# A change to a kernel

A Trainium2 kernel in Tile for eight cores. Each change is traced through the code before it is run; then its result is given, and at the end why.

## The reference

~~~python
import numpy as np
import jax
import jax.numpy as jnp
def _softmax(x, axis=-1):
    return jax.nn.softmax(x, axis=axis)
def _gelu(x):
    return jax.nn.gelu(x, approximate=True)
def _silu(x):
    return jax.nn.silu(x)
def _sigmoid(x):
    return jax.nn.sigmoid(x)
def _layernorm(x, axis=-1, eps=1e-05):
    m = jnp.mean(x, axis=axis, keepdims=True)
    v = jnp.var(x, axis=axis, keepdims=True)
    return (x - m) / jnp.sqrt(v + eps)
def _scatter_add(tgt, idx, src, axis=0):
    return tgt.at[idx].add(src)
def _segment_sum(src, seg, n):
    return jax.ops.segment_sum(src, seg, n)
kernel_name = 'mk_xattn_ffn_d1_seqx_r4_f427bd'
def setup_float32(seed: int=0):
    np.random.seed(seed)
    _w = jnp.asarray
    def _rec_inputs():
        import jax
        import jax.numpy as jnp
        _rk = jax.random.key(0)
        x = -0.0002928 + 1 * jax.random.normal(jax.random.fold_in(_rk, 1), (16, 128, 256), jnp.float32)
        _lenS = 128 - jax.random.randint(jax.random.fold_in(_rk, 7), (16,), 0, max(1, 128 // 4) + 1, jnp.int32)
        _lenS2 = 128 - jax.random.randint(jax.random.fold_in(_rk, 8), (16,), 0, max(1, 128 // 4) + 1, jnp.int32)
        _ctx_1024P = jax.random.normal(jax.random.fold_in(_rk, 11), (16, 16, 256), jnp.float32)
        _ctx_1024c = jax.random.dirichlet(jax.random.fold_in(_rk, 511), 0.3 * jnp.ones((16,), jnp.float32), (16, 128))
        _ctx_1024t = jnp.einsum('bsk,bkd->bsd', _ctx_1024c, _ctx_1024P)
        _ctx_1024t = _ctx_1024t * jax.lax.rsqrt(jnp.mean(jnp.square(_ctx_1024t)) + 1e-12) * 0.953939
        ctx_1024 = -1.39393e-06 + 0.999914 * (_ctx_1024t + 0.3 * jax.random.normal(jax.random.fold_in(_rk, 611), (16, 128, 256), jnp.float32))
        return (x, ctx_1024)
    x, ctx_1024 = _rec_inputs()
    def _L0_xattn_setup():
        import jax, jax.numpy as jnp
        import numpy as np
        EMBED = 256
        HEADS = 16
        HIDDEN = 256
        HEAD_DIM = EMBED // HEADS
        key = jax.random.key(0)
        ks = jax.random.split(key, 9)
        s = 1.0 / np.sqrt(HIDDEN)
        return {'q': jax.random.normal(ks[0], (2, 512, HIDDEN), jnp.float32), 'k': jax.random.normal(ks[1], (2, 512, HIDDEN), jnp.float32), 'v': jax.random.normal(ks[2], (2, 512, HIDDEN), jnp.float32), 'wq': jax.random.normal(ks[3], (HIDDEN, EMBED), jnp.float32) * s, 'bq': jax.random.normal(ks[4], (EMBED,), jnp.float32) * s, 'wk': jax.random.normal(ks[5], (HIDDEN, EMBED), jnp.float32) * s, 'bk': jax.random.normal(ks[6], (EMBED,), jnp.float32) * s, 'wv': jax.random.normal(ks[7], (HIDDEN, EMBED), jnp.float32) * s, 'bv': jax.random.normal(ks[8], (EMBED,), jnp.float32) * s}
    _L0_xattn_all = _L0_xattn_setup()
    _L0_xattn_in = {k: v for k, v in _L0_xattn_all.items() if k in ('wq', 'bq', 'wk', 'bk', 'wv', 'bv')}
    del _L0_xattn_all
    def _L0_ffn_setup():
        import jax, jax.numpy as jnp
        import numpy as np
        N_EMBED = 256
        FFN_HIDDEN = 1024
        NUM_EXPERTS = 8
        TOP_K = 2
        key = jax.random.key(0)
        ks = jax.random.split(key, 8)
        d, f, E = (N_EMBED, FFN_HIDDEN, NUM_EXPERTS)
        s_d = 1.0 / np.sqrt(d)
        s_f = 1.0 / np.sqrt(f)
        return {'x': jax.random.normal(ks[0], (2, 512, d), dtype=jnp.float32), 'Wg': jax.random.uniform(ks[1], (d, E), jnp.float32, -s_d, s_d), 'bg': jax.random.uniform(ks[2], (E,), jnp.float32, -s_d, s_d), 'W1': jax.random.uniform(ks[3], (E, d, f), jnp.float32, -s_d, s_d), 'b1': jax.random.uniform(ks[4], (E, f), jnp.float32, -s_d, s_d), 'W2': jax.random.uniform(ks[5], (E, f, d), jnp.float32, -s_f, s_f), 'b2': jax.random.uniform(ks[6], (E, d), jnp.float32, -s_f, s_f)}
    _L0_ffn_all = _L0_ffn_setup()
    _L0_ffn_in = {k: v for k, v in _L0_ffn_all.items() if k in ('Wg', 'bg', 'W1', 'b1', 'W2', 'b2')}
    del _L0_ffn_all
    return {'x': x, 'ctx_1024': ctx_1024, 'L0_xattn_wq': _L0_xattn_in['wq'], 'L0_xattn_bq': _L0_xattn_in['bq'], 'L0_xattn_wk': _L0_xattn_in['wk'], 'L0_xattn_bk': _L0_xattn_in['bk'], 'L0_xattn_wv': _L0_xattn_in['wv'], 'L0_xattn_bv': _L0_xattn_in['bv'], 'L0_ffn_Wg': _L0_ffn_in['Wg'], 'L0_ffn_bg': _L0_ffn_in['bg'], 'L0_ffn_W1': _L0_ffn_in['W1'], 'L0_ffn_b1': _L0_ffn_in['b1'], 'L0_ffn_W2': _L0_ffn_in['W2'], 'L0_ffn_b2': _L0_ffn_in['b2']}
def reference_float32(x, ctx_1024, L0_xattn_wq, L0_xattn_bq, L0_xattn_wk, L0_xattn_bk, L0_xattn_wv, L0_xattn_bv, L0_ffn_Wg, L0_ffn_bg, L0_ffn_W1, L0_ffn_b1, L0_ffn_W2, L0_ffn_b2):
    import jax
    import jax.numpy as jnp
    def _L0_xattn_ref(q, k, v, wq, bq, wk, bk, wv, bv):
        import jax, jax.numpy as jnp
        import numpy as np
        EMBED = 256
        HEADS = 16
        HIDDEN = 256
        HEAD_DIM = EMBED // HEADS
        B = q.shape[0]
        def split_heads(x):
            return x.reshape(B, -1, HEADS, HEAD_DIM).transpose(0, 2, 1, 3)
        qh = split_heads(q @ wq + bq)
        kh = split_heads(k @ wk + bk)
        vh = split_heads(v @ wv + bv)
        scale = 1.0 / np.sqrt(HEAD_DIM).astype(np.float32)
        scores = jnp.einsum('bhqd,bhkd->bhqk', qh, kh) * scale
        probs = jax.nn.softmax(scores, axis=-1)
        out = jnp.einsum('bhqk,bhkd->bhqd', probs, vh)
        return out.transpose(0, 2, 1, 3).reshape(B, -1, EMBED)
    def _L0_ffn_ref(x, Wg, bg, W1, b1, W2, b2):
        import jax, jax.numpy as jnp
        import numpy as np
        N_EMBED = 256
        FFN_HIDDEN = 1024
        NUM_EXPERTS = 8
        TOP_K = 2
        gate_scores = jax.nn.softmax(x @ Wg + bg, axis=-1)
        topk_scores, topk_idx = jax.lax.top_k(gate_scores, TOP_K)
        topk_scores = topk_scores / (jnp.sum(topk_scores, axis=-1, keepdims=True) + 1e-08)
        onehot = jax.nn.one_hot(topk_idx, NUM_EXPERTS, dtype=x.dtype)
        combine_w = jnp.einsum('bsk,bske->bse', topk_scores, onehot)
        output = jnp.zeros_like(x)
        for e in range(NUM_EXPERTS):
            h = jax.nn.gelu(x @ W1[e] + b1[e])
            y = h @ W2[e] + b2[e]
            output = output + y * combine_w[..., e:e + 1]
        return output
    x = x + _L0_xattn_ref(_layernorm(x, axis=-1), ctx_1024, ctx_1024, L0_xattn_wq, L0_xattn_bq, L0_xattn_wk, L0_xattn_bk, L0_xattn_wv, L0_xattn_bv)
    x = x + _L0_ffn_ref(_layernorm(x, axis=-1), L0_ffn_Wg, L0_ffn_bg, L0_ffn_W1, L0_ffn_b1, L0_ffn_W2, L0_ffn_b2)
    return x
_drawn_inputs = setup_float32
def setup_float32(seed=0):
    import zlib
    import numpy as np
    out = dict(_drawn_inputs(seed))
    spreads = {}
    factors = {'L0_xattn_bq': 3.251, 'L0_xattn_bk': 8.0, 'L0_ffn_b1': 6.962, 'L0_ffn_b2': 4.934}
    for name, (base, spread) in spreads.items():
        noise = np.random.default_rng([zlib.crc32(name.encode()), seed]).standard_normal(out[name].shape)
        drawn = base * np.exp(spread * noise) if base else spread * noise
        out[name] = jnp.asarray(drawn.astype(out[name].dtype))
    for name, factor in factors.items():
        out[name] = (out[name] * factor).astype(out[name].dtype)
    return out
def setup_inputs():
    return {k: jnp.asarray(v).astype(jnp.bfloat16) for k, v in setup_float32(0).items()}
def reference(**inputs):
    out = reference_float32(**{k: v.astype(jnp.float32) for k, v in inputs.items()})
    return jax.tree.map(lambda v: v.astype(jnp.bfloat16), out)
~~~

## The kernel

This version passes the check below. Parts that the changes do not touch are left out, as marked.

~~~python
import contextlib
import concourse.bass as bass
import concourse.tile as tile
from concourse import dve_ops
from concourse import mybir
from concourse.libnrt import (
    PhysicalAddress,
    get_dma_mask_from_physical,
    logical_to_physical_core_id,
)
F32 = mybir.dt.float32
BF16 = mybir.dt.bfloat16
I32 = mybir.dt.int32
U32 = mybir.dt.uint32
ALU = mybir.AluOpType
ACT = mybir.ActivationFunctionType
AX = mybir.AxisListType
ENG = mybir.EngineType
NE = 8
WIN = 256
def input_shard_spec():
    cores = ("core_a", "core_b", "hbm")
    return {"x": (cores, None, None), "ctx_1024": (cores, None, None)}
def kernel(tc, ins, outs):
    nc = tc.nc
    out = outs[0]
    x_d, ctx_d = ins["x"], ins["ctx_1024"]
    nosync = mybir.DependencyInfo(
        mybir.DependencyClass.NoSync, mybir.DependencyReason.DATA
    )
    def after(inst, dep):
        tc.add_manual_dep(inst.ins, dep.ins.name, nosync, reason="shape register")
    with contextlib.ExitStack() as st:
# ... lines 34 to 36 left out
        def sb(shape, dt, name):
            return cst.tile(shape, dt, name=name)
        def tmp(shape, name, dt=F32):
            return wrk.tile(shape, dt, name=name)
        kpn = "(k p) n -> p k n"
        x_sb = sb([128, 2, 256], BF16, "x_sb")
        nc.sync.dma_start(x_sb[:], x_d[:, :, :].rearrange("b t d -> t b d"))
        c_sb = sb([128, 2, 256], BF16, "c_sb")
        nc.scalar.dma_start(c_sb[:], ctx_d[:, :, :].rearrange("b t d -> t b d"))
        wkn = sb([128, 2, 256], BF16, "wkn")
        nc.sync.dma_start(wkn[:], ins["L0_xattn_wk"][:, :].rearrange(kpn, p=128))
        wqn = sb([128, 2, 256], BF16, "wqn")
        nc.scalar.dma_start(wqn[:], ins["L0_xattn_wq"][:, :].rearrange(kpn, p=128))
        nc.scalar.preload_act_table(ACT.Exp)
        wv = sb([128, 2, 256], BF16, "wv")
        nc.sync.dma_start(wv[:], ins["L0_xattn_wv"][:, :].rearrange(kpn, p=128))
        bv_b = sb([128, 256], BF16, "bv_b")
        nc.sync.dma_start(bv_b[:], ins["L0_xattn_bv"][:].partition_broadcast(128))
        wg_bf = sb([128, 2, 8], BF16, "wg_bf")
        nc.scalar.dma_start(wg_bf[:], ins["L0_ffn_Wg"][:, :].rearrange(kpn, p=128))
        bg_b = sb([128, 8], BF16, "bg_b")
        nc.sync.dma_start(bg_b[:], ins["L0_ffn_bg"][:].partition_broadcast(128))
        b1n = sb([128, 128], BF16, "b1n")
        nc.scalar.dma_start(
            b1n[0:64, :], ins["L0_ffn_b1"][:, :].rearrange("e (a p) -> (e a) p", p=128)
        )
        w1 = [sb([128, 2, 1024], BF16, f"w1_{e}") for e in range(NE)]
        w2 = [sb([128, 8, 256], BF16, f"w2_{e}") for e in range(NE)]
        for e in range(NE):
            nc.sync.dma_start(w1[e][:], ins["L0_ffn_W1"][e, :, :].rearrange(kpn, p=128))
        for e in range(NE):
            nc.sync.dma_start(w2[e][:], ins["L0_ffn_W2"][e, :, :].rearrange(kpn, p=128))
        ident = sb([128, 128], BF16, "ident")
        nc.gpsimd.memset(ident[:], 0.0)
        nc.gpsimd.affine_select(
            out=ident[:], in_=ident[:], compare_op=ALU.not_equal, fill=1.0, base=0,
            pattern=[[-1, 128]], channel_multiplier=1,
        )
        bqrow = sb([128, 16, 32], BF16, "bqrow")
        nc.vector.memset(bqrow[:], 0.0)
        nc.gpsimd.dma_start(
            bqrow[0:1, :, 0:16], ins["L0_xattn_bq"][:].rearrange("(o h d) -> o h d", o=1, d=16)
        )
        warm_w = sb([128, 512], BF16, "warm_w")
        nc.vector.memset(warm_w[:], 0.5)
        mhalf = sb([128, 2], F32, "mhalf")
        nc.gpsimd.memset(mhalf[:], -0.5)
        wk = sb([128, 2, 16, 32], BF16, "wk")
        wq = sb([128, 2, 16, 32], BF16, "wq")
# ... lines 86 to 90 left out
        for b in range(2):
            nc.vector.memset(negm[b][0][:], 0.0)
            nc.gpsimd.memset(negm[b][1][:], 0.0)
        kc = sb([1, 4], I32, "kc")
        for i, v in enumerate((1, WIN, 2, 4)):
            nc.gpsimd.memset(kc[0:1, i:i + 1], v)
        v_sb = sb([128, 2, 16, 17], BF16, "v_sb")
        nc.gpsimd.memset(v_sb[:, :, :, 16:17], 1.0)
        selm = sb([128, 4, 4], BF16, "selm")
        nc.gpsimd.memset(selm[:], 0.0)
        nc.gpsimd.affine_select(
            out=selm[:], in_=selm[:], compare_op=ALU.not_equal, fill=1.0, base=0,
            pattern=[[-32, 4], [-1, 4]], channel_multiplier=1,
        )
        x1 = sb([128, 2, 256], F32, "x1")
        cT = sb([128, 2, 256], BF16, "cT")
        xT = sb([128, 2, 256], BF16, "xT")
# ... lines 108 to 111 left out
        pT = sb([128, 2, 4, 4, 128], BF16, "pT")
        x1T = sb([128, 2, 2, 128], F32, "x1T")
        x2 = sb([128, 2, 256], BF16, "x2")
        lg = sb([128, 2, 8], F32, "lg")
        mask = sb([128, 2, 8], F32, "mask")
        b1T = sb([128, 64], BF16, "b1T")
        m2 = sb([128, 2, 2, 8], BF16, "m2")
        rk = sb([128, 2, 8], F32, "rk")
        nb = sb([128, 2], F32, "nb")
        mx = sb([128, 2, 8], F32, "mx")
        mi = sb([128, 2, 8], U32, "mi")
        wgc = sb([128, 2, 8], F32, "wgc")
        hv = "p k (h d) -> p k h d"
        def bs(b):
            return slice(b * 128, (b + 1) * 128)
        def loads(ap, eng, lo, hi):
            _, vals = nc.values_load_multi_w_load_instructions(
                ap, engines=[eng], min_val=lo, max_val=hi,
                skip_runtime_bounds_check_because="token counts of 256 tokens",
            )
            return vals
        with tc.psum_pool(name="pa", bufs=1, reuse_waits="tile") as pa:
            def bank(i, dt=F32):
                n = 512 if dt == F32 else 1024
                return pa.tile([128, n], dt, name=f"bank{i}", tag=f"k{i}", bufs=1)
            def keep_busy(tile_, n, heads=16):
                for _ in range(n):
                    nc.tensor.matmul(
                        tile_[:, 0:heads * 32], lhsT=warm_w[:, 0:128], rhs=warm_w[:, 0:heads * 32],
                        start=True, stop=True,
                    )
# ... lines 143 to 148 left out
            def stats(b):
                nc.vector.bn_aggr(mva[:, b, :], s6[b][:])
                nc.vector.tensor_scalar(
                    vea[:, b:b + 1], mva[:, b, 1:2], 1e-5, None, op0=ALU.add
                )
                return nc.gpsimd.tensor_tensor(
                    rsa[:, b:b + 1], vea[:, b:b + 1], mhalf[:, 0:1], op=ALU.pow
                )
            def normed(b):
                nc.vector.tensor_scalar(
                    xn[:, b, :], x_sb[:, b, :], mva[:, b, 0:1], rsa[:, b:b + 1],
                    op0=ALU.subtract, op1=ALU.mult,
                )
# ... lines 162 to 168 left out
            def later(inst):
                after(inst, pow1)
            identf = sb([128, 128], F32, "identf")
# ... lines 172 to 209 left out
            def proj(w, g, k):
                return w[:, k, 4 * g:4 * g + 4, :].rearrange("p h d -> p (h d)")
            def keys(b, ps, groups):
                for g in groups:
                    for k in range(2):
                        nc.tensor.matmul(
                            ps[:, g * 128:(g + 1) * 128], lhsT=proj(wk, g, k), rhs=cT[:, k, bs(b)],
                            start=k == 0, stop=k == 1,
                        )
            def flip(b, i):
                tp = bank(i, BF16)
                for k in range(2):
                    nc.tensor.transpose(
                        tp[:, k * 128:(k + 1) * 128], xn[:, b, k * 128:(k + 1) * 128], ident[:]
                    )
                nc.vector.tensor_copy(
                    xT[:, :, bs(b)], tp[:, 0:256].rearrange("p (k n) -> p k n", k=2)
                )
# ... lines 228 to 240 left out
            def scores(b, tags, warm=0):
                sbk = [bank(t) for t in tags]
                keep_busy(sbk[0], warm)
                for g in range(4):
                    for j in range(4):
                        r = slice(32 * j, 32 * j + 16)
                        nc.tensor.matmul(
                            sbk[j][:, g * 128:(g + 1) * 128], lhsT=qT[r, b, g, :], rhs=kT[r, b, g, :],
                            start=True, stop=True,
                        )
                return sbk
            def maxes(b, p, sbk):
                for j in (2 * p, 2 * p + 1):
                    nc.vector.tensor_reduce(
                        negm[b][p][:, j, 0:4], sbk[j][:].rearrange("p (g n) -> p g n", g=4),
                        axis=AX.X, op=ALU.max, negate=True,
                    )
            def flip_max(b, p, i, copy):
                tp = bank(i, BF16)
                nc.tensor.transpose(
                    tp[:, 0:128], negm[b][p][:].rearrange("p a c -> p (a c)"), ident[:]
                )
                r = slice(64 * p, 64 * p + 64)
                copy(mT[r, b, :], tp[r, 0:128])
            def shifted(b, p, tbk, groups):
                for g in groups:
                    for i in range(2):
                        j = 2 * p + i
                        r = slice(32 * j, 32 * j + 16)
                        rr = slice(32 * j, 32 * j + 32)
                        o = tbk[i][:, g * 128:(g + 1) * 128]
                        nc.tensor.matmul(
                            o, lhsT=selm[rr, j, g:g + 1].to_broadcast([32, 128]), rhs=mT[rr, b, :],
                            start=True, stop=False,
                        )
                        nc.tensor.matmul(
                            o, lhsT=kT[r, b, g, :], rhs=qT[r, b, g, :], start=False, stop=True
                        )
            def exp(b, p, i, tbk):
                nc.scalar.activation(
                    pT[:, b, 2 * p + i, :, :], tbk[i][:].rearrange("p (g n) -> p g n", g=4), ACT.Exp
                )
            def values(b, po, js):
                pov = po[:, 0:272].rearrange("p (h d) -> p h d", h=16)
                for j in js:
                    for g in range(4):
                        nc.tensor.matmul(
                            pov[:, 4 * g + j, :], lhsT=pT[:, b, j, g, :],
                            rhs=v_sb[:, b, 4 * g + j, :], start=True, stop=True,
                        )
                return pov.rearrange("p (g j) d -> p g j d", j=4)
            mvf = sb([128, 2, 2], F32, "mvf")
            rsf = sb([128, 2], F32, "rsf")
            at = [tmp([128, 4, 4, 16], f"at{b}") for b in range(2)]
            f6 = [tmp([128, 6 * (b + 1)], f"fs{b}") for b in range(2)]
            ve = [tmp([128, 1], f"fve{b}") for b in range(2)]
            rd = [tmp([128, 4, 4], f"rd{b}") for b in range(2)]
            def attended(b, pov, js):
                pv = pov[:, :, js, :]
                r = rd[b][:, :, js]
                yield nc.vector.reciprocal(r, pv[:, :, :, 16])
                n = js.stop - js.start
                a_ = at[b][:, :, js, :]
                yield nc.vector.tensor_tensor(
                    a_, pv[:, :, :, 0:16], r[:, :, :, None].to_broadcast([128, 4, n, 16]),
                    op=ALU.mult,
                )
                gj = "p (g j d) -> p g j d"
                yield nc.vector.tensor_tensor(
                    x1[:, b, :].rearrange(gj, g=4, j=4)[:, :, js, :], a_,
                    xb[:, b, :].rearrange(gj, g=4, j=4)[:, :, js, :], op=ALU.add,
                )
            def moments(b):
                if b == 0:
                    yield nc.vector.bn_stats(f6[b][:], x1[:, b, :])
                yield nc.vector.bn_aggr(mvf[:, b, :], f6[b][:])
                v = nc.vector.tensor_scalar(ve[b][:], mvf[:, b, 1:2], 1e-5, None, op0=ALU.add)
                nc.gpsimd.tensor_tensor(rsf[:, b:b + 1], ve[b][:], mhalf[:, 0:1], op=ALU.pow)
                yield v
            def gate_flip(b, i):
                xp = bank(i)
                for k in range(2):
                    nc.tensor.transpose(
                        xp[:, k * 128:(k + 1) * 128], x1[:, b, k * 128:(k + 1) * 128], identf[:]
                    )
                (nc.scalar.copy if b else nc.vector.tensor_copy)(
                    x1T[:, b, :, :], xp[:, 0:256].rearrange("p (k n) -> p k n", k=2)
                )
            def gate_mm(b, i):
                gp_ = bank(i)
                for k in range(2):
                    nc.tensor.matmul(
                        gp_[:, 0:8], lhsT=x1T[:, b, k, :], rhs=wgc[:, k, :],
                        start=k == 0, stop=k == 1,
                    )
                return gp_
            def top2(b, gp_):
                yield nc.vector.scalar_tensor_tensor(
                    lg[:, b, :], in0=gp_[:, 0:8], scalar=rsf[:, b:b + 1], in1=bg_b[:],
                    op0=ALU.mult, op1=ALU.add,
                )
                yield nc.vector.max(mx[:, b, :], lg[:, b, :])
                yield nc.vector.max_index(mi[:, b, :], mx[:, b, :], lg[:, b, :])
                yield nc.vector.tensor_tensor(
                    m2[:, b, :, :], mi[:, b, 0:2][:, :, None].to_broadcast([128, 2, 8]),
                    io8[:, None, :].to_broadcast([128, 2, 8]), op=ALU.is_equal,
                )
                yield nc.vector.tensor_tensor(
                    mask[:, b, :], m2[:, b, 0, :], m2[:, b, 1, :], op=ALU.add
                )
            def norm2(b):
                nc.vector.scalar_tensor_tensor(
                    nb[:, b:b + 1], in0=mvf[:, b, 0:1], scalar=-1.0, in1=rsf[:, b:b + 1],
                    op0=ALU.mult, op1=ALU.mult,
                )
                nc.scalar.activation(
                    x2[:, b, :], x1[:, b, :], ACT.Identity, bias=nb[:, b:b + 1],
                    scale=rsf[:, b:b + 1],
                )
            def rank(o, m, b, start, stop):
                for i in range(2):
                    nc.tensor.matmul(
                        o, lhsT=m[:], rhs=m2[:, b, i, :], start=start and i == 0,
                        stop=stop and i == 1,
                    )
            def run(*gens):
                gens = list(gens)
                while gens:
                    for g in list(gens):
                        if next(g, None) is None:
                            gens.remove(g)
            def windows(e):
                for b in range(2):
                    window(b, e)
            def window(b, e, raw=None):
                n = 128 * (b + 1)
                if raw is None:
                    nc.vector.tensor_scalar(
                        pm[:, b, e, 0:n], io1[:, 0:n], rk[:, b, e:e + 1], None, op0=ALU.is_equal
                    )
                else:
                    nc.vector.tensor_scalar(
                        pm[:, b, e, 0:n], io1[:, 0:n], raw[:, e:e + 1], mask[:, b, e:e + 1],
                        op0=ALU.is_equal, op1=ALU.mult,
                    )
            keep_busy(wb, 1)
            ps = bank(2)
            keys(0, ps, [0, 1])
            flip(0, 3)
            keys(0, ps, [2, 3])
            nc.scalar.copy(kT[:, 0, :, :], ps[:].rearrange("p (g n) -> p g n", g=4))
            normed(1)
            queries(0, 0)
            flip(1, 5)
            ps = bank(4)
            keys(1, ps, range(4))
            nc.scalar.copy(kT[:, 1, :, :], ps[:].rearrange("p (g n) -> p g n", g=4))
            vps = bank(6)
            def v_mm(b):
                for k in range(2):
                    nc.tensor.matmul(
                        vps[:, b * 256:(b + 1) * 256], lhsT=cT[:, k, bs(b)],
                        rhs=wv[:, k, :], start=k == 0, stop=k == 1,
                    )
            v_mm(0)
            s0 = scores(0, [2, 3, 5, 7])
            v_mm(1)
            nc.scalar.copy(
                v_sb[:, :, :, 0:16], vps[:].rearrange("p (b h d) -> p b h d", b=2, h=16)
            )
            queries(1, 1)
            maxes(0, 0, s0)
            maxes(0, 1, s0)
            keep_busy(bank(0), 1)
            flip_max(0, 0, 2, nc.scalar.copy)
            s1 = scores(1, [0, 4, 1, 6])
            maxes(1, 0, s1)
            maxes(1, 1, s1)
            t0a = [bank(2), bank(3)]
            shifted(0, 0, t0a, range(4))
            flip_max(0, 1, 5, nc.scalar.copy)
            wb = bank(7)
            keep_busy(wb, 1)
            exp(0, 0, 0, t0a)
            t0b = [bank(5), bank(7)]
            shifted(0, 1, t0b, range(4))
            exp(0, 0, 1, t0a)
            flip_max(1, 0, 0, nc.scalar.copy)
            wb = bank(4)
            keep_busy(wb, 2)
            po0 = bank(2)
            v0 = values(0, po0, [0])
            t1a = [bank(0), bank(4)]
            shifted(1, 0, t1a, range(4))
            for i in range(2):
                exp(0, 1, i, t0b)
            flip_max(1, 1, 1, nc.vector.tensor_copy)
            values(0, po0, [1])
            for i in range(2):
                exp(1, 0, i, t1a)
            po0b = bank(3)
            v0b = values(0, po0b, [2, 3])
            wgm = po0b[:, 504:512]
            for k in range(2):
                nc.tensor.matmul(
                    wgm, lhsT=ones[:], rhs=wg_bf[:, k, :], start=k == 0, stop=k == 1
                )
            t1b = [bank(1), bank(6)]
            shifted(1, 1, t1b, range(4))
            for i in range(2):
                exp(1, 1, i, t1b)
            nc.scalar.preload_act_table(ACT.Gelu_apprx_tanh)
            wb = bank(7)
            po1 = bank(5)
            v1 = values(1, po1, [0])
            keep_busy(wb, 1)
            values(1, po1, [1])
            run(attended(0, v0, slice(0, 2)))
            run(attended(0, v0b, slice(2, 4)))
            for k in range(2):
                nc.vector.scalar_tensor_tensor(
                    wgc[:, k, :], in0=wgm, scalar=-1.0 / 256, in1=wg_bf[:, k, :],
                    op0=ALU.mult, op1=ALU.add,
                )
            mom0 = moments(0)
            run(attended(1, v1, slice(0, 2)), mom0)
            x1j = x1[:, 1, :].rearrange("p (g j d) -> p g j d", g=4, j=4)
            keep_busy(wb, 1)
            gate_flip(0, 2)
            keep_busy(wb, 1)
            po1b = bank(0)
            v1b = values(1, po1b, [2])
            keep_busy(wb, 1)
            values(1, po1b, [3])
            nc.vector.bn_stats(f6[1][:, 0:6], x1j[:, :, 0:2, :])
            run(attended(1, v1b, slice(2, 4)))
            nc.vector.bn_stats(f6[1][:, 6:12], x1j[:, :, 2:4, :])
            keep_busy(wb, 1)
            g0 = gate_mm(0, 5)
            keep_busy(wb, 2)
            run(moments(1), top2(0, g0))
            gate_flip(1, 1)
            keep_busy(wb, 2)
            norm2(0)
            b1p = bank(0, BF16)
            nc.tensor.transpose(b1p[:, 0:128], b1n[:], ident[:])
            nc.scalar.copy(b1T[:], b1p[:, 0:64])
            g1 = gate_mm(1, 6)
            one_pe = loads(kc[0:1, 0:1], ENG.PE, 1, 256)[0]
            one_x, win_x, two_x, four_x = loads(kc[0:1, :], ENG.Activation, 1, 256)
            rk0p = bank(2)
            rank(rk0p[:, 0:8], utri, 0, True, True)
            cntp = bank(3)
            rank(cntp[:, 0:8], ones, 0, True, False)
            rk1p = bank(4)
            rank(rk1p[:, 0:8], ones, 0, True, False)
            keep_busy(wb, 3)
            t2 = top2(1, g1)
            next(t2)
            nc.vector.tensor_tensor(rk[:, 0, :], rk0p[:, 0:8], mask[:, 0, :], op=ALU.mult)
            next(t2)
            norm2(1)
            next(t2)
            window(0, 0)
            next(t2)
            next(t2)
            rank(cntp[:, 0:8], ones, 1, False, True)
            rank(rk1p[:, 0:8], utri, 1, False, True)
            ex = tmp([128, 2, 8], "ex")
            nc.vector.tensor_tensor(
                ex[:], lg[:], mx[:, :, 0:1].to_broadcast([128, 2, 8]), op=ALU.subtract
            )
            th = tmp([128, 2, 8], "th")
# ... lines 514 to 516 left out
            window(1, 0, rk1p)
            nc.vector.tensor_tensor(rk[:, 1, :], rk1p[:, 0:8], mask[:, 1, :], op=ALU.mult)
            window(0, 1)
            window(1, 1)
# ... lines 521 to 526 left out
        ) as cc, tc.psum_pool(name="pf", bufs=1, reuse_waits="tile") as pf:
# ... lines 528 to 530 left out
            yl = [sb([128, 512 + WIN], BF16, f"yl{i}") for i in range(2)]
            last = slice(256, 512)
            yps = [pf.tile([128, 2, WIN], F32, name=f"yps{i}", tag=f"yp{i}", bufs=1) for i in range(2)]
            for i in range(2):
                nc.tensor.matmul(
                    yps[i][:].rearrange("p a n -> p (a n)"), lhsT=ident[:],
                    rhs=warm_w[:], start=True, stop=True,
                )
            pe_sh = [nc.tensor.shape_register(e) for e in range(NE)]
            pe_bc = [nc.tensor.shape_register(8 + e) for e in range(NE)]
            ac_x = [nc.scalar.shape_register(e) for e in range(NE)]
            ac_h = [nc.scalar.shape_register(8 + e) for e in range(NE)]
# ... lines 543 to 549 left out
            def dve_shapes(e):
                m = nc.vector.move_shape(
                    [dv_h[e], dv_b[e], dv_h[e + 1], dv_b[e + 1]],
                    [
                        [(1, cnt_dve[e]), (WIN, 4)], [(0, cnt_dve[e]), (1, 4)],
                        [(1, cnt_dve[e + 1]), (WIN, 4)], [(0, cnt_dve[e + 1]), (1, 4)],
                    ],
                )
                mv_dv[e] = mv_dv[e + 1] = m
            def set_shapes(e):
                m = nc.tensor.move_shape(
                    [pe_sh[e], pe_bc[e], pe_sh[e + 1], pe_bc[e + 1]],
                    [
                        [(one_pe, cnt_pe[e])], [(0, cnt_pe[e])],
                        [(one_pe, cnt_pe[e + 1])], [(0, cnt_pe[e + 1])],
                    ],
                )
                mv_pe.extend([m, m])
                m = nc.scalar.move_shape(
                    [ac_x[e], ac_h[e], ac_x[e + 1], ac_h[e + 1]],
                    [
                        [(one_x, cnt_act[e]), (win_x, two_x)], [(one_x, cnt_act[e]), (win_x, four_x)],
                        [(one_x, cnt_act[e + 1]), (win_x, two_x)],
                        [(one_x, cnt_act[e + 1]), (win_x, four_x)],
                    ],
                )
                mv_x.extend([m, m])
            def gather(e):
                xg = pf.tile([128, 2, WIN], F32, name="xg", tag="one", bufs=2)
                for dk in range(2):
                    for b in range(2):
                        m = nc.tensor.matmul(
                            xg[:, dk, :].shape_from_register(pe_sh[e]),
                            lhsT=x2[:, b, dk * 128:(dk + 1) * 128],
                            rhs=pm[:, b, e, :].shape_from_register(pe_sh[e]),
                            start=b == 0, stop=b == 1,
                        )
                        after(m, mv_pe[e])
                a = nc.scalar.activation(
                    xe[e][:].shape_from_register(ac_x[e]), xg[:].shape_from_register(ac_x[e]), ACT.Copy
                )
                after(a, mv_x[e])
            def gelu(e, lo, src):
                a = nc.scalar.activation(
                    h[e][:, lo:lo + 4, :].shape_from_register(ac_h[e]),
                    src.shape_from_register(ac_h[e]), ACT.Gelu_apprx_tanh,
                )
                after(a, mv_x[e])
            def layer1(e):
                for hf in range(2):
                    hp = pf.tile([128, 4, WIN], F32, name="hp", tag="two", bufs=2)
                    lo = 4 * hf
                    for i in range(4):
# ... lines 603 to 612 left out
                        for k in range(2):
                            m = nc.tensor.matmul(
                                hp[:, i, :].shape_from_register(pe_sh[e]),
                                lhsT=w1[e][:, k, fb * 128:(fb + 1) * 128],
# ... lines 617 to 634 left out
            def y_of(e, db):
                return yps[db][:, e % 2, :] if e < NE - 1 else y7[db][:]
            def layer2(e):
                for db in range(2):
                    for fb in range(8):
                        m = nc.tensor.matmul(
                            y_of(e, db).shape_from_register(pe_sh[e]),
                            lhsT=w2[e][:, fb, db * 128:(db + 1) * 128],
# ... lines 643 to 646 left out
                if e < 2:
                    nc.scalar.copy(ys[0][:, bass.ds(off_act[e], WIN)], y_of(e, 0))
                else:
                    nc.vector.tensor_copy(
                        (ys, yl)[e == NE - 1][0][:, bass.ds(off_dve[e], WIN)], y_of(e, 0)
                    )
            def layer2_out(e):
                nc.scalar.copy((ys, yl)[e == NE - 1][1][:, bass.ds(off_act[e], WIN)], y_of(e, 1))
            V = nc.vector
            cw = sb([128, 2, 8], F32, "cw")
            ps_ = tmp([128, 2, 8], "posm")
            ph, pt = tmp([128, 2], "ph"), tmp([128, 2], "pt")
            pc = tmp([128, 2, 2], "pc")
            phl = sb([128, 2, 2, 512], BF16, "phl")
            dx = tmp([128, 2, 8], "dx")
            zs, es, rdn = tmp([128, 2], "zs"), tmp([128, 2], "es"), tmp([128, 2], "rdn")
            em, ch = tmp([128, 2, 8], "em"), tmp([128, 2, 8], "ch")
            chs, cts = tmp([128, 2], "chs"), tmp([128, 2], "cts")
            cum = tmp([128, 8], "cum")
            def wide(ap):
                return ap[:, :, None].to_broadcast([128, 2, 8])
            def one_hots(b, i):
                V.tensor_scalar(
                    phl[:, b, i, :], ios[:], pc[:, b, i:i + 1], None, op0=ALU.is_equal
                )
            xh = sb([128, 256], BF16, "xh")
            xl = sb([128, 256], BF16, "xl")
            nc.gpsimd.tensor_copy(xh[:], x1[:, 1, :])
            nc.gpsimd.tensor_tensor(xl[:], x1[:, 1, :], xh[:], op=ALU.subtract)
            set_shapes(0)
            gather(0)
            gather(1)
            cnt_pe += loads(ci[0:1, 2:8], ENG.PE, 1, 256)
            cnt_act += loads(ci[0:1, 2:8], ENG.Activation, 1, 256)
            V.tensor_tensor_scan(cum[:], ones[:, 0:8], cnt[:], 0.0, op0=ALU.mult, op1=ALU.add)
            V.tensor_scalar(dx[:], th[:], -1.0, 1.0, op0=ALU.mult, op1=ALU.add)
            V.tensor_tensor(off[:], cum[:], cnt[:], op=ALU.subtract)
            windows(3)
            V.tensor_copy(ci[0:1, 8:16], off[0:1, :])
            V.reciprocal(dx[:], dx[:])
            V.tensor_tensor(
                ps_[:], rk[:], off[:, None, :].to_broadcast([128, 2, 8]), op=ALU.add
            )
            windows(4)
            layer1(0)
            set_shapes(2)
            gather(2)
            off_act = loads(ci[0:1, 8:16], ENG.Activation, 0, 512)
            V.scalar_tensor_tensor(
                ex[:], in0=th[:], scalar=1.0, in1=dx[:], op0=ALU.add, op1=ALU.mult
            )
            V.tensor_tensor(ps_[:], ps_[:], mask[:], op=ALU.mult)
            windows(5)
            off_dve = (None, None) + tuple(loads(ci[0:1, 10:16], ENG.DVE, 0, 512))
            cnt_dve = (None,) * 3 + tuple(loads(ci[0:1, 3:8], ENG.DVE, 1, 256))
            V.tensor_reduce(zs[:], ex[:], axis=AX.X, op=ALU.add)
            V.tensor_reduce(ph[:], ps_[:], axis=AX.X, op=ALU.max)
            V.tensor_tensor(em[:], ex[:], mask[:], op=ALU.mult)
            V.tensor_reduce(pt[:], ps_[:], axis=AX.X, op=ALU.add)
            V.tensor_scalar(pc[:, :, 0], ph[:], -257.0, None, op0=ALU.add)
            V.tensor_reduce(es[:], em[:], axis=AX.X, op=ALU.add)
            V.scalar_tensor_tensor(
                pc[:, :, 1], in0=pt[:], scalar=-257.0, in1=ph[:], op0=ALU.add, op1=ALU.subtract
            )
            windows(6)
# ... lines 712 to 716 left out
            V.scalar_tensor_tensor(
                es[:], in0=zs[:], scalar=1e-8, in1=es[:], op0=ALU.mult, op1=ALU.add
            )
            V.tensor_tensor(ch[:], ps_[:], wide(ph), op=ALU.is_equal)
            windows(7)
            V.reciprocal(rdn[:], es[:])
            one_hots(0, 0)
            V.tensor_tensor(cw[:], em[:], wide(rdn), op=ALU.mult)
            one_hots(0, 1)
            V.tensor_tensor(ch[:], ch[:], cw[:], op=ALU.mult)
            V.tensor_reduce(cts[:], cw[:], axis=AX.X, op=ALU.add)
            V.tensor_reduce(chs[:], ch[:], axis=AX.X, op=ALU.add)
            nc.gpsimd.tensor_copy(cwb[:, :, 0:8], cw[:])
            layer1(2)
            set_shapes(6)
# ... lines 732 to 736 left out
            one_hots(1, 1)
            V.tensor_tensor(tci[:, :, 1, 1], cts[:], chs[:], op=ALU.subtract)
            dve_shapes(3)
            layer1(3)
            gather(5)
            tcp = pf.tile([128, 4, 2], F32, name="tcp", tag="one", bufs=2)
# ... lines 743 to 755 left out
            cTp = pf.tile([128, 2, 128], BF16, name="cTp", tag="one", bufs=2)
# ... lines 757 to 770 left out
            def weights(s):
                nc.vector.tensor_scalar(
                    sm[:, s, :], io1[:], tcs[:, s, 0:1], tcs[:, s, 1:2],
                    op0=ALU.is_equal, op1=ALU.mult,
                )
            layer1(6)
# ... lines 777 to 787 left out
            y7 = [pf.tile([128, WIN], F32, name=f"y7{db}", tag="one", bufs=2) for db in range(2)]
            for db in range(2):
                nc.tensor.matmul(
                    y7[db][:], lhsT=ident[:], rhs=warm_w[:, 0:WIN], start=True, stop=True
                )
            layer2(7)
            layer2_out(7)
            o_sb = [sb([128, 256], BF16, f"o_sb{b}") for b in range(2)]
            acc = [pf.tile([128, 256], F32, name=f"acc{b}", tag=f"yp{b}", bufs=1) for b in range(2)]
            ysl = sb([128, 4, 256], BF16, "ysl")
            def put(b, lhsT, rhs, start=False, stop=False):
                nc.tensor.matmul(acc[b][:], lhsT=lhsT, rhs=rhs, start=start, stop=stop)
            def slots(t, tiles):
                for i, s in enumerate(tiles):
                    for db in range(2):
                        nc.tensor.transpose(
                            t[:, i, db, :], (ys, yl)[s > 1][db][:, s * 128:(s + 1) * 128], ident[:]
                        )
            def combine(b, tiles, stop=False):
                for s in tiles:
                    put(b, sm[:, s, b * 128:(b + 1) * 128], ysl[:, s, :], stop=stop and s == tiles[-1])
            tp = pf.tile([128, 2, 2, 128], BF16, name="tp", tag="two", bufs=2)
# ... lines 810 to 812 left out
            )
            for b in range(2):
                put(b, cwT[:, b, :], b2t[:], start=True)
            put(1, ident[:], xh[:])
            put(1, ident[:], xl[:])
            for s in (2, 3):
                tp = pf.tile(
                    [128, 2, 2, 128], BF16, name="tp", tag="two" if s == 2 else "one", bufs=2
                )
                slots(tp, [s])
                (nc.vector.tensor_copy if s == 3 else nc.scalar.copy)(
                    ysl[:, s, :].rearrange("p (d n) -> p d n", d=2), tp[:, 0, :, :]
                )
            combine(0, [0, 1])
            combine(1, [0, 1])
            combine(0, [2, 3], stop=True)
            combine(1, [2, 3], stop=True)
            ov = out[:, :, :].rearrange("(r b) t d -> b t r d", b=2)
            nc.vector.tensor_tensor(o_sb[0][:], acc[0][:], x1[:, 0, :], op=ALU.add)
            nc.scalar.copy(o_sb[1][:], acc[1][:])
            for arm in tc.SwitchCoreId([ENG.Pool, ENG.SP, ENG.Activation]):
                rank = arm.logical % 8
                root = logical_to_physical_core_id(
                    arm.logical - rank, arm.node_id_4, trn_type="TRN2"
                )
                me = arm.pa.phys
                if rank == 0:
                    cc.wait_entry_barrier(synchronizes=[t[:] for t in every])
                    for b in range(2):
                        nc.sync.dma_start(ov[b, :, 0, :], o_sb[b][:])
                    for r in range(1, 8):
                        p = logical_to_physical_core_id(
                            arm.logical + r, arm.node_id_4, trn_type="TRN2"
                        )
                        inc = bin(get_dma_mask_from_physical(p, root)).count("1")
                        t = every[r - 1]
                        cc.wait_inc(cc.sems[r - 1], 2 * inc, acquire=[t[:]])
                        q = (nc.gpsimd, nc.sync, nc.scalar)[r % 3]
                        q.dma_start(ov[:, :, r, :].rearrange("b t d -> t b d"), t[:])
                else:
                    pa_ = PhysicalAddress.from_phys(root, node_id=arm.node_id_4)
                    for b in range(2):
                        cc.remote_dma(
                            every[rank - 1][:, b, :], o_sb[b][:], remote_sem=cc.sems[rank - 1],
                            pid=pa_.pnc, routing_id=pa_.rid,
                            dma_engine_mask=get_dma_mask_from_physical(me, root),
                        )
~~~

## The check

Each version is built for the chip and then run in the instruction-level simulator with its race detector on. The run must end, and the outputs must be finite and agree with the reference within bounds. A version can fail by a data race, a semaphore race, a deadlock, NaN or inf, wrong values, a read of memory that it has not written, or a refusal by the build. The simulator fills memory that was never written with NaN and refuses most reads of bytes that still belong to an earlier tile. Tile gives a tile its slot at its first write; tiles of one tag take their slots in the order in which the code first writes them, while other ready work may be reordered; a deadlock over slots is found when the kernel is built.

## Change 1, to the kernel above

~~~diff
--- before.py
+++ after.py
@@ -1,4 +1,5 @@
 import contextlib
+import itertools
 import concourse.bass as bass
 import concourse.tile as tile
 from concourse import dve_ops
@@ -53,7 +54,11 @@
         bv_b = sb([128, 256], BF16, "bv_b")
         nc.sync.dma_start(bv_b[:], ins["L0_xattn_bv"][:].partition_broadcast(128))
         wg_bf = sb([128, 2, 8], BF16, "wg_bf")
-        nc.scalar.dma_start(wg_bf[:], ins["L0_ffn_Wg"][:, :].rearrange(kpn, p=128))
+        for k in range(2):
+            nc.scalar.dma_start(
+                wg_bf[:, k, :],
+                ins["L0_ffn_Wg"][:, :].rearrange("(g k q) n -> k g q n", g=4, k=2)[k],
+            )
         bg_b = sb([128, 8], BF16, "bg_b")
         nc.sync.dma_start(bg_b[:], ins["L0_ffn_bg"][:].partition_broadcast(128))
         b1n = sb([128, 128], BF16, "b1n")
@@ -307,7 +312,7 @@
                 )
                 gj = "p (g j d) -> p g j d"
                 yield nc.vector.tensor_tensor(
-                    x1[:, b, :].rearrange(gj, g=4, j=4)[:, :, js, :], a_,
+                    x1[:, b, 64 * js.start:64 * js.stop].rearrange(gj, g=4, j=n), a_,
                     xb[:, b, :].rearrange(gj, g=4, j=4)[:, :, js, :], op=ALU.add,
                 )
             def moments(b):
@@ -317,23 +322,14 @@
                 v = nc.vector.tensor_scalar(ve[b][:], mvf[:, b, 1:2], 1e-5, None, op0=ALU.add)
                 nc.gpsimd.tensor_tensor(rsf[:, b:b + 1], ve[b][:], mhalf[:, 0:1], op=ALU.pow)
                 yield v
-            def gate_flip(b, i):
-                xp = bank(i)
-                for k in range(2):
-                    nc.tensor.transpose(
-                        xp[:, k * 128:(k + 1) * 128], x1[:, b, k * 128:(k + 1) * 128], identf[:]
-                    )
-                (nc.scalar.copy if b else nc.vector.tensor_copy)(
-                    x1T[:, b, :, :], xp[:, 0:256].rearrange("p (k n) -> p k n", k=2)
-                )
-            def gate_mm(b, i):
-                gp_ = bank(i)
-                for k in range(2):
+            def gate_flip(b, k, ps):
+                nc.tensor.transpose(ps, x1[:, b, 128 * k:128 * k + 128], identf[:])
+            def gate_mm(b, gp_, ks):
+                for k in ks:
                     nc.tensor.matmul(
                         gp_[:, 0:8], lhsT=x1T[:, b, k, :], rhs=wgc[:, k, :],
                         start=k == 0, stop=k == 1,
                     )
-                return gp_
             def top2(b, gp_):
                 yield nc.vector.scalar_tensor_tensor(
                     lg[:, b, :], in0=gp_[:, 0:8], scalar=rsf[:, b:b + 1], in1=bg_b[:],
@@ -348,13 +344,17 @@
                 yield nc.vector.tensor_tensor(
                     mask[:, b, :], m2[:, b, 0, :], m2[:, b, 1, :], op=ALU.add
                 )
+            def pl(ap):
+                return ap.rearrange("p (g k q) -> p k g q", k=2, g=4)
+            def x1p(b):
+                return x1[:, b, :].rearrange("p (k g q) -> p k g q", k=2, g=4)
             def norm2(b):
                 nc.vector.scalar_tensor_tensor(
                     nb[:, b:b + 1], in0=mvf[:, b, 0:1], scalar=-1.0, in1=rsf[:, b:b + 1],
                     op0=ALU.mult, op1=ALU.mult,
                 )
                 nc.scalar.activation(
-                    x2[:, b, :], x1[:, b, :], ACT.Identity, bias=nb[:, b:b + 1],
+                    pl(x2[:, b, :]), x1p(b), ACT.Identity, bias=nb[:, b:b + 1],
                     scale=rsf[:, b:b + 1],
                 )
             def rank(o, m, b, start, stop):
@@ -449,46 +449,57 @@
             shifted(1, 1, t1b, range(4))
             for i in range(2):
                 exp(1, 1, i, t1b)
-            nc.scalar.preload_act_table(ACT.Gelu_apprx_tanh)
             wb = bank(7)
             po1 = bank(5)
             v1 = values(1, po1, [0])
             keep_busy(wb, 1)
             values(1, po1, [1])
+            keep_busy(wb, 1)
             run(attended(0, v0, slice(0, 2)))
             run(attended(0, v0b, slice(2, 4)))
-            for k in range(2):
-                nc.vector.scalar_tensor_tensor(
-                    wgc[:, k, :], in0=wgm, scalar=-1.0 / 256, in1=wg_bf[:, k, :],
-                    op0=ALU.mult, op1=ALU.add,
-                )
-            mom0 = moments(0)
-            run(attended(1, v1, slice(0, 2)), mom0)
-            x1j = x1[:, 1, :].rearrange("p (g j d) -> p g j d", g=4, j=4)
-            keep_busy(wb, 1)
-            gate_flip(0, 2)
-            keep_busy(wb, 1)
             po1b = bank(0)
             v1b = values(1, po1b, [2])
+            xp0 = bank(2)
+            gate_flip(0, 0, xp0[:, 0:128])
+            gate_flip(0, 1, xp0[:, 128:256])
+            values(1, po1b, [3])
+            nc.scalar.copy(x1T[:, 0, :, :], xp0[:, 0:256].rearrange("p (k n) -> p k n", k=2))
+            nc.scalar.preload_act_table(ACT.Gelu_apprx_tanh)
+            def centred():
+                for k in range(2):
+                    yield nc.vector.scalar_tensor_tensor(
+                        wgc[:, k, :], in0=wgm, scalar=-1.0 / 256, in1=wg_bf[:, k, :],
+                        op0=ALU.mult, op1=ALU.add,
+                    )
+            def stats1(k):
+                yield nc.vector.bn_stats(
+                    f6[1][:, 6 * k:6 * k + 6], x1[:, 1, 128 * k:128 * k + 128]
+                )
+            mom0 = moments(0)
+            run(attended(1, v1, slice(0, 2)), itertools.chain(mom0, centred()))
+            run(attended(1, v1b, slice(2, 4)), stats1(0))
+            run(stats1(1))
             keep_busy(wb, 1)
-            values(1, po1b, [3])
-            nc.vector.bn_stats(f6[1][:, 0:6], x1j[:, :, 0:2, :])
-            run(attended(1, v1b, slice(2, 4)))
-            nc.vector.bn_stats(f6[1][:, 6:12], x1j[:, :, 2:4, :])
+            xp1 = [bank(1), bank(6)]
+            gate_flip(1, 0, xp1[0][:, 0:128])
+            g0 = bank(5)
+            gate_mm(0, g0, [0, 1])
+            keep_busy(wb, 2)
+            gate_flip(1, 1, xp1[1][:, 0:128])
+            for k in range(2):
+                nc.scalar.copy(x1T[:, 1, k, :], xp1[k][:, 0:128])
+            g1 = bank(2)
+            gate_mm(1, g1, [0])
             keep_busy(wb, 1)
-            g0 = gate_mm(0, 5)
-            keep_busy(wb, 2)
+            gate_mm(1, g1, [1])
             run(moments(1), top2(0, g0))
-            gate_flip(1, 1)
-            keep_busy(wb, 2)
             norm2(0)
             b1p = bank(0, BF16)
             nc.tensor.transpose(b1p[:, 0:128], b1n[:], ident[:])
             nc.scalar.copy(b1T[:], b1p[:, 0:64])
-            g1 = gate_mm(1, 6)
             one_pe = loads(kc[0:1, 0:1], ENG.PE, 1, 256)[0]
             one_x, win_x, two_x, four_x = loads(kc[0:1, :], ENG.Activation, 1, 256)
-            rk0p = bank(2)
+            rk0p = bank(6)
             rank(rk0p[:, 0:8], utri, 0, True, True)
             cntp = bank(3)
             rank(cntp[:, 0:8], ones, 0, True, False)
@@ -671,8 +682,8 @@
                 )
             xh = sb([128, 256], BF16, "xh")
             xl = sb([128, 256], BF16, "xl")
-            nc.gpsimd.tensor_copy(xh[:], x1[:, 1, :])
-            nc.gpsimd.tensor_tensor(xl[:], x1[:, 1, :], xh[:], op=ALU.subtract)
+            nc.gpsimd.tensor_copy(pl(xh[:]), x1p(1))
+            nc.gpsimd.tensor_tensor(pl(xl[:]), x1p(1), pl(xh[:]), op=ALU.subtract)
             set_shapes(0)
             gather(0)
             gather(1)
@@ -828,7 +839,7 @@
             combine(0, [2, 3], stop=True)
             combine(1, [2, 3], stop=True)
             ov = out[:, :, :].rearrange("(r b) t d -> b t r d", b=2)
-            nc.vector.tensor_tensor(o_sb[0][:], acc[0][:], x1[:, 0, :], op=ALU.add)
+            nc.vector.tensor_tensor(pl(o_sb[0][:]), pl(acc[0][:]), x1p(0), op=ALU.add)
             nc.scalar.copy(o_sb[1][:], acc[1][:])
             for arm in tc.SwitchCoreId([ENG.Pool, ENG.SP, ENG.Activation]):
                 rank = arm.logical % 8
~~~

### Trace

1. The hunks, in order.
 - `import itertools`.
 - `wg_bf` is loaded by two DMAs with rows permuted by "(g k q) n -> k g q n".
 - `attended` writes `x1[:, b, 64*start:64*stop]`, so x1 columns are permuted.
 - `gate_flip` and `gate_mm` take a PSUM slice and a list of ks.
 - `pl` and `x1p` are new; `norm2` uses them.
 - The middle block is reordered: banks 0, 1, 2, 5, 6, 7, the Gelu table preload, `centred`, `stats1`, and `rk0p` moved from bank 2 to bank 6.
 - `xh`, `xl` and `o_sb[0]` use the un-permuting views.

2. Layout of x1. The natural column is 64g+16j+d. For js=0:2, n=2, the slice is 0:128, rearranged "p (g j d)" with g=4, j=2, d=16: column 32g+16j+d. For js=2:4 the slice is 128:256: column 128+32g+16(j-2)+d. So the new column is 128k+32g+q, with k=j//2 and q=16(j%2)+d, and natural is 64g+32k+q. Both operands `a_` and `xb[...][:, :, js, :]` are [128,4,2,16], and so is the output. But is js always two wide? The calls are slice(0,2) and slice(2,4) for b=0 and b=1, so yes.

3. Does `pl` match? `"p (g k q) -> p k g q"`, k=2, g=4, q=32 gives natural 64g+32k+q in order (k,g,q). `x1p` is "p (k g q) -> p k g q", the stored order. Both are [128,2,4,32], partition first and three free dims. `norm2` then writes x2 in natural order, so `gather`, using `x2[:, b, dk*128:...]`, is unaltered. `xh`, `xl` are natural too, and `put(1, ident[:], xh[:])` needs that. `o_sb[0]` takes `pl(acc[0])`, natural, plus `x1p(0)`, written to natural. One PSUM input and one SBUF input is legal for VectorE. GpSimd touches only SBUF in `xh`/`xl`.

4. Does any other printed reader of x1 remain in natural order? bn_stats over all columns for b=0 is order-independent. `stats1(k)` takes 128 contiguous columns, the same sets as the former `x1j[:, :, 0:2, :]` and `[2:4]`. The gate path takes 128-column halves. Lines left out at 712-770 could in principle read x1; nothing printed there shows it.

5. Gate weights. x1T[:, b, k, :] has partition p = 32g+q holding natural row 64g+32k+q. `wg_bf[:, k, :]` must hold the same. The source Wg [256,8] is rearranged with g=4, k=2, q=32 to [k,g,q,n] and indexed by [k], giving [4,32,8]; the destination is [128,8]. Row p=32g+q from 64g+32k+q: equal to the need. The shapes differ: [128,8] against [4,32,8]. Is that accepted? The destination has 128 partitions in dim 0, the source is DRAM with three dims, and the element order is identical (1024 each). The DMA itself carries a separate pattern for each side, and the Trainium skill describes k as dividing both sides' slowest dims: 4 and 128, so k=4 engines, legal. Whether the builder insists on equal shapes is not shown by any line; the kernel's other DMAs all use equal shapes, such as `bqrow[0:1, :, 0:16]` with "(o h d) -> o h d". That leaves an open builder question, and the verdict cannot rest on it.

6. Does centring survive? `wgm` is ones times wg_bf summed over k, all 256 rows; permutation leaves the sums alone. `wgm = po0b[:, 504:512]` is in bank 3. Each wg_bf half has its own DMA, and both are tracked as writes to wg_bf before the matmuls.

7. PSUM bank 3 life. `wgm` is last read by `centred`, emitted in `run(attended(1, v1, ...), itertools.chain(mom0, centred()))`. The next tile with tag k3 is `cntp = bank(3)`, later. `v0b` (po0b) is read by `attended(0, v0b)` before. Closed by program order.
 `run` steps: `next(g, None) is None` removes a generator, and yields are instructions. `attended` gives three, the chain gives bn_stats, bn_aggr, v, then wgc 0 and 1. Exhausted at both ends.

8. Is `moments(0)` behind x1[:,0] complete? Both `attended(0, ...)` ran before. f6[0] has 6 columns, and the `moments(0)` reads come after. `stats1(0)` interleaves with `attended(1, v1b, slice(2,4))`: it reads x1[:,1,0:128], written by the finished `attended(1, v1, 0:2)`. `stats1(1)` reads 128:256 after the second run. `f6[1]` is 12 wide, and `moments(1)` starts with bn_aggr. All six-column halves are written first.

9. Bank 0. Previous users: `t1a = [bank(0), bank(4)]`, read by exp(1,0,0). Now `po1b=bank(0)` is first written by `values(1, po1b, [2])`, which needs pT[1,2], made by exp(1,1,0) after exp(1,0,·). Fine. `v1b` is read by attended(1, v1b), then `b1p = bank(0, BF16)` follows in order.
 Bank 2: po0 (v0 read in attended(0, v0)), then xp0, then g1, then formerly rk0p. xp0's first write is gate_flip(0,0), which needs x1[0] columns 0:128 from attended(0,v0,...), whose reads of bank 2 end there. xp0's reader is the scalar copy, emitted before g1's first write `gate_mm(1, g1, [0])`. g1 is read by `top2(1, g1)`.

10. Bank 1 and bank 6. t1b = [bank(1), bank(6)], read by exp(1,1,·), emitted earlier. Now xp1 takes both: first written by gate_flip(1,0) in bank 1, gate_flip(1,1) in bank 6. Readers are the two scalar copies. Then `rk0p = bank(6)` is first written by rank after those copies. Bank 6 formerly held g1; that use is gone.
 Bank 5: po1 is read by attended(1, v1), first half. g0 = bank(5) is written by `gate_mm(0, g0, [0,1])` after that run is emitted. Then top2(0,g0) reads. Bank 4: rk1p, after t1a's reads. Bank 7: `wb`.

11. Can a deadlock form? PE order: values(1,po1,[1]), keep_busy, values(1,po1b,[2]), gate_flip(0,0), gate_flip(0,1), values(1,po1b,[3]), keep_busy, gate_flip(1,0), gate_mm(0), keep_busy, gate_flip(1,1), gate_mm(1). gate_flip(0,·) needs attended(0), which needs values(0,·) earlier on PE. gate_flip(1,1) needs attended(1,v1b), which needs values(1,po1b,[2,3]), earlier. gate_mm(0) needs x1T[0] (ACT copy of xp0) and wgc (VectorE), both after earlier PE work. gate_mm(1) needs the ACT copies of xp1. ACT order: exps, xp0 copy, table preload, xp1 copies, norm2, b1T copy. The xp0 copy waits on PE's flips only. No cycle.

12. Accumulation in g1's bank 2: gate_mm(1,g1,[0]) starts with start=True, then `keep_busy(wb, 1)` writes bank 7, then k=1 with start=False. The PSUM rule is that `first_mm` clears bits over its own bank × quadrants, so a bank 7 matmul does not disturb bank 2. In bank 2, nothing else writes between. In xp0, two transposes share a bank, each a complete overwrite, so no sum is lost. po1b has two emission groups of one-shot matmuls with start=True in disjoint columns, likewise safe.

13. x1T and names. gate_flip(b,k,ps) uses x1 F32 and identf F32 into F32 banks. x1T is filled by the copies: b=0 as [128,2,128], b=1 as two [128,128]; read by gate_mm. `gate_mm(0)` spans k=0,1 with start and stop set. Are there remaining callers of the old signature? The removed lines contain them all among those printed. `x1j` is removed and has no other printed reader. `bank(5)` is requested before `xp1` reads end, with no shared tag.

14. The table preload of Gelu now follows the xp0 copy. The copy function appears in every set as filler by the Trainium skill, and no Exp is emitted after it, so the table switch is harmless. `norm2` uses Identity, as it did after the former preload. `th` is computed in left-out lines after the preload, as before.

15. ACT output `pl(x2[:, b, :])` bf16 with three free dims, and the VectorE add with PSUM input three free dims: within an operand's step/count pairs. `rsf` for `norm2(0)` comes from moments(0). In `run(moments(1), top2(0, g0))` top2's first step reads rsf[:,0:1], written by GpSimd earlier in program order.

16. Weighing. The permutation is consistent at every printed reader, the banks turn over in order and no cycle forms. The riskiest new access is gate_mm against permuted `wg_bf`, closed by `"(g k q) n -> k g q n"` with g=4, k=2, matching `32g+q`. The leftover doubt is the unequal DMA shapes [128,8] and [4,32,8], plus unprinted readers of x1. The forecast is a pass.

Verdict before the run: it passes the check (chance of passing: 83 in 100).

### Result

The version passed the check.

## Why change 1 passed

A near version produced NaN or inf:

~~~text
concourse.bass_interp.WorkerFailure: Worker process crashed during simulation: 1 (exit code 1), 2 (exit code 1), 3 (exit code 1), 4 (exit code 1), 5 (exit code 1), 6 (exit code 1), 7 (exit code 1), 8 (exit code 1)
Worker 1 raised bass_rust.NonfiniteError: bank2_536 has 32768 nan elements, 100%
(The other workers' errors are in this exception's `raised`, and on stderr.)
~~~

From that version to this one:

~~~diff
--- before.py
+++ after.py
@@ -456,4 +456,6 @@
             values(1, po1, [1])
             keep_busy(wb, 1)
+            run(attended(0, v0, slice(0, 2)))
+            run(attended(0, v0b, slice(2, 4)))
             po1b = bank(0)
             v1b = values(1, po1b, [2])
@@ -464,6 +466,4 @@
             nc.scalar.copy(x1T[:, 0, :, :], xp0[:, 0:256].rearrange("p (k n) -> p k n", k=2))
             nc.scalar.preload_act_table(ACT.Gelu_apprx_tanh)
-            run(attended(0, v0, slice(0, 2)))
-            run(attended(0, v0b, slice(2, 4)))
             def centred():
                 for k in range(2):
~~~

The riskiest place is the read of `x1[:, 0, :]` by `gate_flip(0, 0, ...)` and `gate_flip(0, 1, ...)`. Tile takes each dependency from the access history in the order the code writes the instructions. A reader written before the writer therefore gets no wait on it, and the flips, so written, see whatever the memory holds.

In this version `run(attended(0, v0, slice(0, 2)))` and `run(attended(0, v0b, slice(2, 4)))` stand above `xp0 = bank(2)` and the two flips. Every column of `x1[:, 0, :]` is written by then: `64 * js.start:64 * js.stop` gives 0:128 and 128:256.

The near version has the same two lines below the flips and below the copy into `x1T[:, 0, :, :]`. Its transposes read `x1[:, 0, :]` before any instruction had written it. The simulator fills such memory with NaN, so the PSUM result became NaN. The message names `bank2_536` with 32768 NaN elements, 100%. That is 128 x 256, the columns that the two transposes fill and that the copy into `x1T[:, 0, :, :]` reads, and fits `xp0` in bank 2. The name does not state the instruction, but the diff moves only these two lines.

The deciding rule comes from the code order and the simulator's NaN fill. On a chip the flips would read stale bytes; not run there.

The trace in hindsight. Step 11 decided it: "gate_flip(0,·) needs attended(0), which needs values(0,·) earlier on PE", with step 9 placing the first write of `xp0` behind the reads of bank 2. Step 8 checks the same order for the statistics.

One idle remark: step 13 says "`bank(5)` is requested before `xp1` reads end, with no shared tag"; that is true but closes nothing.

Step 5 left open whether a [128, 8] destination takes a [4, 32, 8] source; the pass shows that the build accepts it. Steps 4 and 14 rested on left-out lines for other readers of `x1` and for `th`; the pass leaves no wrong value from them in this check.

To carry over. When a Tile kernel's blocks are reordered, check for every moved reader that all writers whose values it needs stand above it in the code, because a reader written first gets no wait on a later writer.
